# Moving the top-16 score shift from VectorE to GpSimd, with the PSUM staging and TensorE waits that went with it

A Trainium2 kernel in raw Bass, reviewed for correctness before it was run.

## The reference

~~~python
import numpy as np
import jax
import jax.numpy as jnp
def _softmax(x, axis=-1):
    return jax.nn.softmax(x, axis=axis)
def _gelu(x):
    return jax.nn.gelu(x, approximate=True)
def _silu(x):
    return jax.nn.silu(x)
def _sigmoid(x):
    return jax.nn.sigmoid(x)
def _layernorm(x, axis=-1, eps=1e-05):
    m = jnp.mean(x, axis=axis, keepdims=True)
    v = jnp.var(x, axis=axis, keepdims=True)
    return (x - m) / jnp.sqrt(v + eps)
def _scatter_add(tgt, idx, src, axis=0):
    return tgt.at[idx].add(src)
def _segment_sum(src, seg, n):
    return jax.ops.segment_sum(src, seg, n)
kernel_name = 'mk_seq_preln_d1_jaxref_r8_f4f777'
def setup_inputs(seed: int=0):
    np.random.seed(seed)
    _w = jnp.asarray
    def _L0_attn_setup():
        import jax, jax.numpy as jnp
        import numpy as np
        import math
        D = 128
        H = 16
        HEAD_D = D // H
        T = 256
        B = 4
        key = jax.random.key(seed)
        k1, k2, k3 = jax.random.split(key, 3)
        x = jax.random.normal(k1, (B, T, D), dtype=jnp.float32)
        w_attn = jax.random.normal(k2, (D, D + 2 * HEAD_D), dtype=jnp.float32) * (1.0 / math.sqrt(D))
        w_proj = jax.random.normal(k3, (D, D), dtype=jnp.float32) * (1.0 / math.sqrt(D))
        return {'x': x, 'w_attn': w_attn, 'w_proj': w_proj}
    _L0_attn_in = _L0_attn_setup()
    def _L0_ffn_setup():
        import jax, jax.numpy as jnp
        import numpy as np
        DIM = 128
        HEADS = 8
        NUM_EXPERTS = 8192
        NUM_KEYS = 32
        DIM_KEY = 64
        TOPK = 16
        def _rmsnorm(v, g):
            scale = jnp.sqrt(jnp.asarray(v.shape[-1], v.dtype))
            n = jnp.maximum(jnp.linalg.norm(v, axis=-1, keepdims=True), 1e-12)
            return v / n * g * scale
        key = jax.random.key(seed)
        ks = jax.random.split(key, 6)
        B, N = (2, 64)
        x = jax.random.normal(ks[0], (B, N, DIM), dtype=jnp.float32)
        gamma = jnp.ones((DIM,), dtype=jnp.float32)
        wq = jax.random.normal(ks[1], (2 * HEADS * DIM_KEY, DIM), dtype=jnp.float32) * 0.02
        keys = jax.random.normal(ks[2], (HEADS, NUM_KEYS, 2, DIM_KEY), dtype=jnp.float32) * 0.02
        table_down = jax.random.normal(ks[3], (NUM_EXPERTS, DIM), dtype=jnp.float32) * 0.02
        table_up = jax.random.normal(ks[4], (NUM_EXPERTS, DIM), dtype=jnp.float32) * 0.02
        return {'x': x, 'gamma': gamma, 'wq': wq, 'keys': keys, 'table_down': table_down, 'table_up': table_up}
    _L0_ffn_in = _L0_ffn_setup()
    _d = {'L0_attn_x': _L0_attn_in['x'], 'L0_attn_w_attn': _L0_attn_in['w_attn'], 'L0_attn_w_proj': _L0_attn_in['w_proj'], 'L0_ffn_gamma': _L0_ffn_in['gamma'], 'L0_ffn_wq': _L0_ffn_in['wq'], 'L0_ffn_keys': _L0_ffn_in['keys'], 'L0_ffn_table_down': _L0_ffn_in['table_down'], 'L0_ffn_table_up': _L0_ffn_in['table_up']}
    _x0 = _d['L0_attn_x']
    _d['L0_attn_x'] = jax.random.normal(jax.random.fold_in(jax.random.key(seed), 1), (16, 256, 128), dtype=_x0.dtype)
    del _x0
    return _d
def reference(L0_attn_x, L0_attn_w_attn, L0_attn_w_proj, L0_ffn_gamma, L0_ffn_wq, L0_ffn_keys, L0_ffn_table_down, L0_ffn_table_up):
    def _L0_attn_ref(x, w_attn, w_proj):
        import jax, jax.numpy as jnp
        import numpy as np
        import math
        D = 128
        H = 16
        HEAD_D = D // H
        T = 256
        B = 4
        Bv, Tv, _ = x.shape
        qkv = x @ w_attn
        q = qkv[..., :D].reshape(Bv, Tv, H, HEAD_D).transpose(0, 2, 1, 3)
        k = qkv[..., D:D + HEAD_D]
        v = qkv[..., D + HEAD_D:]
        scale = 1.0 / math.sqrt(HEAD_D)
        att = jnp.einsum('bhqd,bkd->bhqk', q, k) * scale
        causal = jnp.tril(jnp.ones((Tv, Tv), dtype=bool))
        att = jnp.where(causal[None, None, :, :], att, -jnp.inf)
        att = jax.nn.softmax(att, axis=-1)
        y = jnp.einsum('bhqk,bkd->bhqd', att, v)
        y = y.transpose(0, 2, 1, 3).reshape(Bv, Tv, D)
        return y @ w_proj
    def _L0_ffn_ref(x, gamma, wq, keys, table_down, table_up):
        import jax, jax.numpy as jnp
        import numpy as np
        DIM = 128
        HEADS = 8
        NUM_EXPERTS = 8192
        NUM_KEYS = 32
        DIM_KEY = 64
        TOPK = 16
        def _rmsnorm(v, g):
            scale = jnp.sqrt(jnp.asarray(v.shape[-1], v.dtype))
            n = jnp.maximum(jnp.linalg.norm(v, axis=-1, keepdims=True), 1e-12)
            return v / n * g * scale
        B, N, D = x.shape
        xn = _rmsnorm(x, gamma)
        gate = xn
        q = gate @ wq.T
        q = q.reshape(B, N, 2, HEADS, DIM_KEY).transpose(2, 0, 1, 3, 4)
        sim = jnp.einsum('pbnhd,hkpd->pbnhk', q, keys)
        sx, ix = jax.lax.top_k(sim[0], TOPK)
        sy, iy = jax.lax.top_k(sim[1], TOPK)
        all_scores = (sx[..., :, None] + sy[..., None, :]).reshape(B, N, HEADS, TOPK * TOPK)
        all_indices = (ix[..., :, None] * NUM_KEYS + iy[..., None, :]).reshape(B, N, HEADS, TOPK * TOPK)
        scores, pk = jax.lax.top_k(all_scores, TOPK)
        indices = jnp.take_along_axis(all_indices, pk, axis=-1)
        wd = table_down[indices]
        wu = table_up[indices]
        h = jnp.einsum('bnd,bnhkd->bnhk', xn, wd)
        h = jax.nn.gelu(h, approximate=False) * jax.nn.softmax(scores, axis=-1)
        out = jnp.einsum('bnhk,bnhkd->bnd', h, wu)
        return out
    x = L0_attn_x
    x = x + _L0_attn_ref(_layernorm(x, axis=-1), L0_attn_w_attn, L0_attn_w_proj)
    x = x + _L0_ffn_ref(_layernorm(x, axis=-1), L0_ffn_gamma, L0_ffn_wq, L0_ffn_keys, L0_ffn_table_down, L0_ffn_table_up)
    return x
_drawn_inputs = setup_inputs
def setup_inputs(seed=0):
    import zlib
    import numpy as np
    out = dict(_drawn_inputs(seed))
    spreads = {'L0_ffn_gamma': (1.0, 0.6)}
    factors = {'L0_ffn_wq': 8.0, 'L0_ffn_keys': 8.0, 'L0_ffn_table_down': 8.0, 'L0_ffn_table_up': 8.0}
    for name, (base, spread) in spreads.items():
        noise = np.random.default_rng([zlib.crc32(name.encode()), seed]).standard_normal(out[name].shape)
        drawn = base * np.exp(spread * noise) if base else spread * noise
        out[name] = jnp.asarray(drawn.astype(out[name].dtype))
    for name, factor in factors.items():
        out[name] = (out[name] * factor).astype(out[name].dtype)
    return out
~~~

## The kernel before

This version passed the check below.

Parts that the change does not touch are left out, as marked.

~~~python
import concourse.bass as bass
from concourse import mybir
from contextlib import ExitStack
FP32 = mybir.dt.float32
BF16 = mybir.dt.bfloat16
FP16 = mybir.dt.float16
INT32 = mybir.dt.int32
ALU = mybir.AluOpType
ACT = mybir.ActivationFunctionType
AX = mybir.AxisListType
P = 128
BATCHES, T, D = 16, 256, 128
TILES = T // P
H, HD = 16, 8
FH, KEYS, DK = 8, 32, 64
EXPERTS = KEYS * KEYS
CH = EXPERTS // P
TOPK = 16
LISTS = 2 * FH
LN_EPS = 1e-5
MASKED = -float(2 ** 100)
LOWEST = -3.0e38
SIM_PEAK = float(2 ** 15)
EXPONENT = 0x7f800000
K_PIECE = (0, 0, 0, 1, 1, 2)
Q_RANGES = ((0, 3), (3, 2), (5, 1))
LOADS = len(K_PIECE) + len(Q_RANGES)
STACK = len(K_PIECE) * HD
RANKED = 8
NEAR_BLOCKS = ((0, 2, 1, 7), (2, 2, 1, 4))
FAR_BLOCK = (4, 4, 1, 2)
NEAR = KEYS + sum(na * nb for _, na, _, nb in NEAR_BLOCKS)
PAIRS = NEAR + FAR_BLOCK[1] * FAR_BLOCK[3] + KEYS
RANK_X, RANK_Y = 23, 31
BANK = 512
ATT_STEPS = 12
WIDE_STEPS = 6
MAX_BANK = (2, 1, 2, 1, 2, 0)
BUFS = 3
LAST = BATCHES - 1
POOL_HEADS = {LAST - 1: 6, LAST: 2}
# ... lines 42 to 45 left out
def build(nc, x, w_attn, w_proj, gamma, wq, keys, down, up, consts, out):
    ctx = ExitStack()
    with ctx:
        def sb(name, shape, dt=FP32):
            return ctx.enter_context(nc.sbuf_tensor(name, shape, dt))
        raised = {}
        def signal(name, per_batch=1):
            sem = ctx.enter_context(nc.semaphore(name))
# ... lines 54 to 59 left out
        q_scratch = nc.dram_tensor("q_scratch", (3, P, T), BF16, kind="Internal").ap()
        SEL = P + 2 * BANK + T
# ... lines 62 to 122 left out
        ranked = sb("ranked", [P, TILES, FH, RANK_Y + RANKED + 1])
        best = ranked[:, :, :, 0:TOPK]
        left = sb("left", [P, TILES, FH, KEYS])
        near = sb("near", [P, FH, NEAR])
        cand = sb("cand", [P, FH, PAIRS])
        size = sb("size", [P, TILES, FH])
        cut = sb("cut", [P, TILES, FH])
        shifted = sb("shifted", [P, TILES, FH, TOPK])
        exps = sb("exps", [P, TILES, FH, TOPK])
        total = sb("total", [P, TILES, FH])
        log_total = sb("log_total", [P, TILES, FH])
# ... lines 134 to 143 left out
        score = [ctx.enter_context(nc.psum_tensor(f"score{n}", [P, EXPERTS], FP32)) for n in range(BUFS)]
        att = [score[2][:, n * BANK:(n + 1) * BANK] for n in range(2)]
        misc = [ctx.enter_context(nc.psum_tensor(f"misc{n}", [P, BANK], FP32)) for n in range(2)]
        weights_in = signal("weights_in")
# ... lines 148 to 197 left out
        unit_step = signal("unit_step", 9)
        sel_made = signal("sel_made")
        cut_scaled = signal("cut_scaled")
        norms_made = signal("norms_made")
        sim_high = signal("sim_high", 2)
        sim_low = signal("sim_low", 2)
        piece_tp = signal("piece_tp", 2)
        piece_t_made = signal("piece_t_made", 2)
        hidden = signal("hidden", 2)
        act_made = signal("act_made", 2)
        KEY_STEPS = LISTS + FH
        SEARCHES = TILES * LISTS
        SUM_STEPS = len(NEAR_BLOCKS) + 3
        PAIR_STEPS = SUM_STEPS + 3 * FH
        size_made = signal("size_made")
        cut_made = signal("cut_made")
        key_step = signal("key_step", TILES * KEY_STEPS)
        top_placed = signal("top_placed")
        first_placed = signal("first_placed")
        pair_step = signal("pair_step", TILES * PAIR_STEPS)
        shifted_made = signal("shifted_made")
        exps_made = signal("exps_made")
        total_made = signal("total_made")
        log_made = signal("log_made")
        lse_step = signal("lse_step")
        scores_made = signal("scores_made", TILES * FH)
        prob_made = signal("prob_made", TILES * FH)
        prob_masked = signal("prob_masked", TILES * FH)
        acc_added = signal("acc_added", TILES * (FH - 1))
        late_added = signal("late_added", 2)
        last_hidden = signal("last_hidden", 2)
        last_act = signal("last_act", 2)
        last_gated = signal("last_gated", 2)
        x2_copied = signal("x2_copied", 16)
        x2_moved = signal("x2_moved", 16)
        xn_kept_in = signal("xn_kept_in", 16)
        acc_tp = signal("acc_tp", 2)
        gated = signal("gated", 2)
        down_made = signal("down_made", 2)
        fin_made = signal("fin_made")
# ... lines 238 to 384 left out
        def _(eng):
            def make_xhat(b):
# ... lines 387 to 390 left out
                if later(b):
                    eng.wait_ge(xhat_tp, at(xhat_tp, b, 0))
                eng.tensor_tensor(xhat[:, :, :], xin[:, :, :], mv1[:, :, 0:1].broadcast_to([P, TILES, D]),
                                  ALU.subtract).then_inc(x_centred, 1)
                eng.wait_ge(rstd1_made, every(rstd1_made, b))
                eng.wait_ge(x_centred, every(x_centred, b))
                eng.tensor_tensor(xhat[:, :, :], xhat[:, :, :], rstd1[:, :].unsqueeze(2).broadcast_to([P, TILES, D]),
                                  ALU.mult).then_inc(xhat_made, 1)
            def qk_low_piece(b):
# ... lines 400 to 402 left out
                    eng.wait_ge(ahead_in, at(ahead_in, b, 0))
                    eng.wait_ge(scratch_in, at(scratch_in, b, 0))
                eng.tensor_tensor(qk_piece[:, 2, :], qk_rest[:, :], qk_piece[:, 1, :],
                                  ALU.subtract).then_inc(qk_low, 1)
            def make_xn(b):
                eng.wait_ge(ln2_step, every(ln2_step, b))
                eng.wait_ge(x2_made, every(x2_made, b))
                if later(b):
                    eng.wait_ge(xn_made, at(xn_made, b, 0))
                if later(b):
                    eng.wait_ge(xn_tp, at(xn_tp, b, 0))
                eng.tensor_tensor(scale2[:, :], bounded[:, :], half_neg[:, :], ALU.pow).then_inc(scale2_made, 1)
                value = held(eng, every(scale2_made, b))
                eng.wait_ge(setup_pool, 1)
                eng.wait_ge(scale2_made, value)
                for j in range(TILES):
                    eng.tensor_scalar(xn[:, j, :], x2[:, j, :], mv2[:, j, 0:1], scale2[:, j:j + 1],
                                      ALU.subtract, ALU.mult).then_inc(xn_made, 1)
            def sim_low_piece(b, j):
                eng.wait_ge(sim_high, at(sim_high, b, j + 1))
                if later(b):
                    eng.wait_ge(piece_tp, at(piece_tp, b, 0))
                v = sim[:, j, :].rearrange("p (h k) -> p h k", h=FH)
                eng.tensor_tensor(pieces[:, j, :, 1, :], v, pieces[:, j, :, 0, :],
                                  ALU.subtract).then_inc(sim_low, 1)
            def add_head(b, j, h):
                last = j * FH + h == FH + POOL_HEADS.get(b, FH) - 1 if isinstance(b, int) else False
                eng.wait_ge(prob_masked, at(prob_masked, b, j * FH + h + 1))
                if h == 1:
                    if later(b):
                        eng.wait_ge(acc_tp, at(acc_tp, b, 0))
                    so_far = prob[:, j * FH, :]
                else:
                    eng.wait_ge(acc_added, at(acc_added, b, j * (FH - 1) + h - 1))
                    so_far = acc[:, j, :]
                eng.tensor_tensor(acc[:, j, :], so_far, prob[:, j * FH + h, :],
                                  ALU.add).then_inc(acc_added, FH - h if last else 1)
            def prologue():
                eng.memset(half_neg[:, :], -0.5).then_inc(setup_pool, 1)
                eng.memset(v_blocks[:, :, :], 0.0).then_inc(setup_pool, 1)
                eng.memset(one_blocks[:, :], 0.0).then_inc(setup_pool, 1)
                eng.memset(all_ones[:, :], 1.0).then_inc(setup_pool, 1)
                eng.wait_ge(setup_pool, 4)
                eng.memset(one_blocks[:, :].rearrange("p (m w) -> p m w", m=4)[:, :, 0:HD],
                           1.0).then_inc(setup_pool, 1)
                make_xhat(0)
                qk_low_piece(0)
                make_xhat(1)
                make_xhat(2)
                qk_low_piece(1)
                eng.wait_ge(unit_step, 3)
                eng.tensor_tensor(unit_inv[:, :], unit[:, :], half_neg[:, 0:1], ALU.pow).then_inc(unit_step, 1)
                make_xn(0)
                qk_low_piece(2)
                sim_low_piece(0, 0)
                sim_low_piece(0, 1)
            def iteration(i, d, f, a, m, p):
                if a:
                    make_xn(i + 1)
                if p:
                    make_xhat(i + 3)
                if f:
                    add_head(i, 0, 1)
                    add_head(i, 0, 2)
                    add_head(i, 0, 3)
                if p:
                    qk_low_piece(i + 3)
                if f:
                    for h in range(4, FH):
                        add_head(i, 0, h)
                if f:
                    for h in range(1, POOL_HEADS.get(i, FH) if isinstance(i, int) else FH):
                        if a and not m and h == 3:
                            sim_low_piece(i + 1, 0)
                            sim_low_piece(i + 1, 1)
                        add_head(i, 1, h)
                if m:
                    sim_low_piece(i + 1, 0)
                    sim_low_piece(i + 1, 1)
            schedule(eng, prologue, iteration)
        @block.scalar
        def _(eng):
            def xhat_back(b):
                eng.wait_ge(xhat_tp, every(xhat_tp, b))
                if later(b):
                    eng.wait_ge(v_made, at(v_made, b, 0))
                eng.activation(xhat_t[:, :], misc[1][:, 0:T], ACT.Copy).then_inc(xhat_t_made, 1)
            def qk_high_piece(b):
                eng.wait_ge(qk_made, every(qk_made, b))
                if later(b):
                    eng.wait_ge(stack_in, at(stack_in, b, 0))
                    eng.wait_ge(ahead_in, at(ahead_in, b, 0))
                    eng.wait_ge(scratch_in, at(scratch_in, b, 0))
                eng.activation(qk_piece[:, 0, :], misc[1][:, :], ACT.Copy).then_inc(qk_high, 1)
            def qk_middle_piece(b):
# ... lines 498 to 505 left out
            def copy_v(b):
# ... lines 507 to 511 left out
                eng.activation(v_blocks[:, :, :].rearrange("p j (m w) -> p j m w", m=4)[:, :, :, 0:HD],
                               v_next[:, :, :].unsqueeze(2).broadcast_to([P, TILES, 4, HD]),
                               ACT.Copy).then_inc(v_copied, 1)
            def max_scores_back(b, w):
                eng.wait_ge(max_scores, at(max_scores, b, w + 1))
                if w == 0 and later(b):
                    eng.wait_ge(max_step, at(max_step, b, 0))
                src = score[MAX_BANK[w]]
                if w < 2:
                    dst = halves[0][:, 8 * w:8 * w + 8, 0, :]
# ... lines 522 to 562 left out
            def fin_back(b):
                eng.wait_ge(down_made, every(down_made, b))
                if later(b):
                    eng.wait_ge(out_stored, at(out_stored, b, 0))
                bank = score[2] if isinstance(b, int) and b == LAST else misc[1]
                eng.activation(fin[:, :, :].rearrange("p j d -> p (j d)"), bank[:, 0:TILES * D],
                               ACT.Copy).then_inc(fin_made, 1)
# ... lines 570 to 593 left out
            def activate(b, j, on=True):
                if j == 0:
                    eng.preload_act_table_set("gelu_and_others")
                eng.wait_ge(hidden, at(hidden, b, 2))
                eng.activation(act_t[:, :, j * P:(j + 1) * P], score[j][:, :].rearrange("p (c t) -> p c t", t=P),
                               ACT.Gelu).then_inc(act_made, 1)
                if j == 1 and on:
                    eng.preload_act_table_set("natural_log_exp_and_others")
            def activate_last(j):
                eng.wait_ge(last_hidden, j + 1)
                eng.wait_ge(av_made, every(av_made, LAST))
                eng.activation(act_last[:, :, j * P:(j + 1) * P], score[2][:, :].rearrange("p (c t) -> p c t", t=P),
                               ACT.Gelu).then_inc(last_act, 1)
                if j == 1:
# ... lines 608 to 612 left out
            def best_exp(b):
                eng.wait_ge(shifted_made, every(shifted_made, b))
                if not later(b):
                    eng.wait_ge(unit_step, 9)
                eng.activation(exps[:, :, :, :].rearrange("p j h k -> p (j h k)"),
                               shifted[:, :, :, :].rearrange("p j h k -> p (j h k)"), ACT.Exp,
                               scale=unit[:, :]).then_inc(exps_made, 1)
            def log_sum(b):
                eng.wait_ge(total_made, every(total_made, b))
                eng.activation(log_total[:, :, :], total[:, :, :], ACT.Ln).then_inc(log_made, 1)
            def pair_probs(b, j, h):
# ... lines 624 to 627 left out
                if later(b):
                    eng.wait_ge(acc_added, at(acc_added, b - 1, j * (FH - 1) + max(h, 1)))
                    if isinstance(b, int) and b == LAST and j == 1 and h >= POOL_HEADS[LAST - 1]:
                        eng.wait_ge(acc_tp, at(acc_tp, b, 0))
                elif g == 0:
                    eng.wait_ge(setup_dve, 3)
                    eng.wait_ge(norms_made, 1)
# ... lines 635 to 670 left out
            def iteration(i, d, f, a, m, p):
# ... lines 672 to 741 left out
                if f:
                    for h in range(FH):
                        pair_probs(i, 1, h)
                        if d and h == (5 if a else 0):
                            fin_back(i - 1)
                elif d:
                    fin_back(i - 1)
            schedule(eng, prologue, iteration)
        @block.vector
        def _(eng):
# ... lines 752 to 765 left out
            def qk_remainder(b):
# ... lines 767 to 770 left out
                eng.tensor_tensor(qk_rest[:, :], misc[1][:, :], qk_piece[:, 0, :],
                                  ALU.subtract).then_inc(qk_rest_made, 1)
            def fold_max(b, first, last):
                if first == 0:
# ... lines 775 to 828 left out
            def sum_pairs(b, j):
# ... lines 830 to 834 left out
                xs = sim[:, j, :].rearrange("p (h a k) -> p h a k", a=2, k=KEYS)[:, :, 0, :]
                eng.tensor_tensor(near[:, :, 0:KEYS], xs, tops_y[:, :, 0:1].broadcast_to([P, FH, KEYS]),
                                  ALU.add).then_inc(pair_step, 1)
                def block(whole, col, a0, na, b0, nb):
                    dst = whole[:, :, col:col + na * nb].rearrange("p h (a b) -> p h a b", b=nb)
                    xs = tops_x[:, :, a0:a0 + na].unsqueeze(3).broadcast_to([P, FH, na, nb])
                    ys = tops_y[:, :, b0:b0 + nb].unsqueeze(2).broadcast_to([P, FH, na, nb])
                    eng.tensor_tensor(dst, xs, ys, ALU.add).then_inc(pair_step, 1)
                    return col + na * nb
                col = KEYS
                for shape in NEAR_BLOCKS:
                    col = block(near, col, *shape)
                if j == 1:
                    eng.wait_ge(pair_step, at(pair_step, b, PAIR_STEPS))
                col = block(cand, col, *FAR_BLOCK)
                eng.tensor_tensor(cand[:, :, col:PAIRS], left[:, j, :, :], first_x.broadcast_to([P, FH, KEYS]),
                                  ALU.add).then_inc(pair_step, 1)
            def select_pairs(b, j):
                n = j * PAIR_STEPS
                value = held(eng, at(pair_step, b, n + len(NEAR_BLOCKS) + 1))
                eng.wait_ge(setup_dve, 1)
                eng.wait_ge(pair_step, value)
                n += SUM_STEPS
                for h in range(FH):
                    eng.max(best[:, j, h, 0:8], near[:, h, :]).then_inc(pair_step, 1)
                for half in range(2):
                    value = held(eng, at(pair_step, b, n + (half + 1) * FH // 2))
                    eng.wait_ge(setup_dve, 1)
                    eng.wait_ge(pair_step, value)
                    for h in range(half * FH // 2, (half + 1) * FH // 2):
                        eng.match_replace(cand[:, h, 0:NEAR], best[:, j, h, 0:8], near[:, h, :],
                                          LOWEST).then_inc(pair_step, 1)
                n += FH
                for half in range(2):
                    value = held(eng, at(pair_step, b, n + (half + 1) * FH // 2))
                    eng.wait_ge(setup_dve, 1)
                    eng.wait_ge(pair_step, value)
                    for h in range(half * FH // 2, (half + 1) * FH // 2):
                        eng.max(best[:, j, h, 8:16], cand[:, h, :]).then_inc(pair_step, 1)
            def shift_best(b):
                firsts = score[0][:, 0:TILES * FH].rearrange("p (j h k) -> p j h k", j=TILES, k=1)
                eng.wait_ge(pair_step, every(pair_step, b))
                if later(b):
                    eng.wait_ge(gated, at(gated, b - 1, 1))
                eng.tensor_copy(firsts, best[:, :, :, 0:1]).then_inc(first_placed, 1)
                eng.wait_ge(first_placed, every(first_placed, b))
                eng.tensor_tensor(shifted[:, :, :, :], best[:, :, :, :],
                                  firsts.broadcast_to([P, TILES, FH, TOPK]), ALU.subtract).then_inc(shifted_made, 1)
            def bound_sizes(b):
                ends = ranked[:, :, :, TOPK - 1:RANK_Y + RANKED:RANKED]
                eng.tensor_reduce(size[:, :, :], ends, AX.X, ALU.add,
                                  apply_absolute_value=True).then_inc(size_made, 1)
            def place_cut(b):
                value = held(eng, every(size_made, b))
                eng.wait_ge(setup_dve, 1)
                eng.wait_ge(size_made, value)
                eng.scalar_tensor_tensor(cut[:, :, :], size[:, :, :], -1.5 * float(2 ** -21), best[:, :, :, TOPK - 1],
                                         ALU.mult, ALU.add).then_inc(cut_made, 1)
            def scale_cut(b):
                value = held(eng, every(cut_made, b))
                eng.wait_ge(setup_dve, 1)
                eng.wait_ge(cut_made, value)
                eng.tensor_scalar(cut[:, :, :], cut[:, :, :], unit[:, :], None, ALU.mult).then_inc(cut_scaled, 1)
            def sum_best(b):
                eng.wait_ge(exps_made, every(exps_made, b))
                eng.tensor_reduce(total[:, :, :], exps[:, :, :, :], AX.X, ALU.add).then_inc(total_made, 1)
            def log_sum_exp(b):
                if later(b):
                    eng.wait_ge(prob_made, at(prob_made, b, 0))
                eng.wait_ge(log_made, every(log_made, b))
                eng.scalar_tensor_tensor(neg_lse[:, :, :], best[:, :, :, 0], neg_unit[:, :],
                                         log_total[:, :, :], ALU.mult, ALU.subtract).then_inc(lse_step, 1)
            def mask(b, j, h):
                g = j * FH + h
                if g == 0:
                    eng.wait_ge(cut_scaled, every(cut_scaled, b))
                eng.wait_ge(prob_made, at(prob_made, b, g + 1))
                eng.scalar_tensor_tensor(prob[:, g, :], score[g % BUFS][:, :], cut[:, j, h:h + 1], prob[:, g, :],
                                         ALU.is_ge, ALU.mult).then_inc(prob_masked, 1)
            def add_late_heads():
# ... lines 915 to 920 left out
            def gate_last(j):
# ... lines 922 to 924 left out
                if j == 0:
                    eng.wait_ge(down_made, at(down_made, LAST, 0))
                    eng.tensor_tensor(gated_t[:, :, toks], score[1][:, :].rearrange("p (c t) -> p c t", t=P),
                                      act_last[:, :, toks], ALU.mult).then_inc(gated, 1)
                    return
                for half in range(2):
# ... lines 931 to 933 left out
            def gate(b, j):
# ... lines 935 to 938 left out
                toks = slice(j * P, (j + 1) * P)
                eng.tensor_tensor(gated_t[:, :, toks], score[j][:, :].rearrange("p (c t) -> p c t", t=P),
                                  act_t[:, :, toks], ALU.mult).then_inc(gated, 1)
            def prologue():
                for stack in (k_ahead, k_stack):
# ... lines 944 to 956 left out
                eng.wait_ge(wkey_made, 1)
                eng.tensor_scalar(wkey[:, :], score[0][:, BANK:2 * BANK], gam[:, 0:1], None,
                                  ALU.mult).then_inc(wkey_read, 1)
                eng.wait_ge(wkey_read, 1)
# ... lines 961 to 963 left out
                eng.wait_ge(norms_made, 1)
                eng.tensor_reduce(unit[:, :], score[0][:, 0:BANK], AX.X, ALU.max).then_inc(unit_step, 1)
                eng.wait_ge(unit_step, 2)
                eng.tensor_scalar(unit[:, :], unit[:, :], 1e-30, D / SIM_PEAK ** 2, ALU.max,
# ... lines 968 to 979 left out
                eng.wait_ge(unit_step, 8)
                eng.tensor_scalar(sel_unit[:, :], sel[:, :], unit[:, :], None, ALU.mult).then_inc(sel_made, 1)
                eng.tensor_scalar(neg_unit[:, :], unit[:, :], -1.0, None, ALU.mult).then_inc(unit_step, 1)
                make_y(0)
                norm_x2(0)
                qk_remainder(2)
                fold_max(1, 0, 6)
            def iteration(i, d, f, a, m, p):
                if f:
                    select_keys(i)
                    sum_pairs(i, 0)
                    select_pairs(i, 0)
                    sum_pairs(i, 1)
                    select_pairs(i, 1)
                if a:
                    make_y(i + 1)
                if d and f:
                    gate(i - 1, 0)
                if f:
                    shift_best(i)
                if a:
                    norm_x2(i + 1)
                if p:
                    ln1(i + 3)
                if f:
                    bound_sizes(i)
                    sum_best(i)
                if d and f:
                    gate(i - 1, 1)
                if m:
                    fold_max(i + 2, 0, 1)
                if f:
                    log_sum_exp(i)
                if m:
                    fold_max(i + 2, 1, 2)
                if f:
                    place_cut(i)
                if m:
# ... lines 1018 to 1030 left out
                if f:
# ... lines 1032 to 1035 left out
                    for h in range(1, FH):
                        mask(i, 1, h)
                if f and not a:
                    add_late_heads()
                    gate_last(0)
# ... lines 1041 to 1043 left out
        def _(eng):
            def fold_keys():
                eng.wait_ge(weights_in, 6 * 16)
                eng.wait_ge(max_kept, every(max_kept, 0))
                for l in range(LISTS):
                    ins = eng.matmul(score[0][:, BANK + l * KEYS:BANK + (l + 1) * KEYS], wqs[:, l * D:(l + 1) * D],
                                     keyt[:, l * KEYS:(l + 1) * KEYS], start=True, stop=True)
                ins.then_inc(wkey_made, 1)
# ... lines 1052 to 1062 left out
                eng.matmul(misc[1][:, 0:T], wa[:, 0:D], xhat_t[:, :], start=True, stop=True)
                eng.matmul(misc[1][:, T:2 * T], wa[:, 2 * HD:D + 2 * HD], xhat_t[:, :],
                           start=True, stop=True).then_inc(qk_made, 1)
                for j in range(TILES):
                    ins = eng.matmul(misc[0][:, j * HD:(j + 1) * HD], xhat_t[:, j * P:(j + 1) * P],
                                     wa[:, D + HD:D + 2 * HD], start=True, stop=True)
                ins.then_inc(v_made, 1)
            def scores_for_max(b, w, d=False):
                if w == 0:
                    eng.wait_ge(ahead_in, every(ahead_in, b))
                    if later(b):
                        eng.wait_ge(att_probs, at(att_probs, b, 0))
                elif w == 1:
                    if d:
                        eng.wait_ge(act_made, every(act_made, b - 3))
                elif w < 5:
                    eng.wait_ge(max_kept, at(max_kept, b, w - 1))
                elif later(b - 1 if isinstance(b, int) else b):
                    eng.wait_ge(shifted_made, every(shifted_made, b - 2))
                for u in (2 * w, 2 * w + 1):
                    bank = score[MAX_BANK[w]][:, (u % 2) * BANK:(u % 2 + 1) * BANK]
                    nh, nk, h0, j = (4, P, 4 * u, 0) if u < 4 else (2, T, 2 * (u - 4), 1)
                    for n in range(nh):
                        eng.matmul(bank[:, n * nk:(n + 1) * nk], q_ahead[:, h0 + n, j * P:(j + 1) * P],
                                   k_ahead[:, 0:nk], start=n == 0, stop=False)
                    late = bank.rearrange("p (n k) -> p n k", k=nk)[:, :, nk - P:nk]
                    ins = eng.matmul(late, ident_bf, mask_q[:, 0:nh, :], start=False, stop=True)
                ins.then_inc(max_scores, 1)
            def max_transpose(b, reader, of_batch):
                eng.wait_ge(max_step, every(max_step, b))
                eng.wait_ge(reader, every(reader, of_batch))
                eng.transpose(misc[0][0:H * TILES, 0:P], neg_max[:, :, :].rearrange("p h j -> p (h j)"),
                              ident[:, :]).then_inc(max_tp, 1)
            def scores_for_probs(b, u):
                if u == 0:
                    eng.wait_ge(stack_in, every(stack_in, b))
                    eng.wait_ge(max_row_in, every(max_row_in, b))
                    if not later(b):
                        eng.wait_ge(ones_in, 16)
                    if isinstance(b, int) and b < 2:
                        eng.wait_ge(max_kept, every(max_kept, b))
                    else:
                        eng.wait_ge(prob_masked, at(prob_masked, b - 2, TILES * FH - 1))
                elif u > 1:
                    eng.wait_ge(att_probs, at(att_probs, b, u - 1))
                bank = att[u % 2]
# ... lines 1109 to 1154 left out
            def hidden_units(b, j, chunks, source):
# ... lines 1156 to 1159 left out
                for c in chunks:
                    ins = eng.matmul(score[j][:, c * P:(c + 1) * P], wdt[:, c * P:(c + 1) * P],
                                     source[:, j * P:(j + 1) * P], start=True, stop=True)
                if chunks[-1] == CH - 1:
                    ins.then_inc(hidden, 1)
            def last_hidden_units(j):
# ... lines 1166 to 1169 left out
                for c in range(CH):
                    ins = eng.matmul(score[2][:, c * P:(c + 1) * P], wdt[:, c * P:(c + 1) * P],
                                     xn_t[:, j * P:(j + 1) * P], start=True, stop=True)
                ins.then_inc(last_hidden, 1)
            def piece_transposes(b, j, reader, value):
                eng.wait_ge(sim_kept, every(sim_kept, b))
                eng.wait_ge(reader, value)
                eng.wait_ge(sim_low, at(sim_low, b, j + 1))
                dst = misc[j][:, :].bitcast(FP16)
                for h in range(FH):
                    ins = eng.transpose(dst[:, h * P:(h + 1) * P],
                                        pieces[:, j, h, :, :].rearrange("p s k -> p (s k)"), ident_h[:, :])
                ins.then_inc(piece_tp, 1)
            def pair_scores(b, j, h, a, m):
                g = j * FH + h
                if h == 0:
                    eng.wait_ge(piece_t_made, at(piece_t_made, b, j + 1))
                    if not later(b):
                        eng.wait_ge(sel_made, 1)
                if g < 2:
                    if m and g == 0:
                        eng.wait_ge(max_kept, every(max_kept, b + 2))
                    elif g == 0:
                        eng.wait_ge(shifted_made, every(shifted_made, b))
                    if later(b):
                        eng.wait_ge(gated, at(gated, b - 1, g + 1))
                    elif g == 1:
                        eng.wait_ge(max_kept, at(max_kept, b + 2, 4))
                elif g == 2 and m:
                    eng.wait_ge(max_kept, at(max_kept, b + 2, 5))
                elif g == 2 and a:
                    eng.wait_ge(att_probs, every(att_probs, b + 1))
                elif g == 2:
                    eng.wait_ge(last_act, 2)
                else:
                    eng.wait_ge(prob_masked, at(prob_masked, b, g - 2))
                for half in range(2):
                    cols = slice(half * BANK, (half + 1) * BANK)
                    ins = eng.matmul(score[g % BUFS][:, cols], pieces_t[:, j, h, :], sel_unit[:, cols],
                                     start=True, stop=True)
                ins.then_inc(scores_made, 1)
            def acc_transposes(b, j, m=False):
# ... lines 1212 to 1216 left out
                for c in range(CH):
                    ins = eng.transpose(score[j][:, c * P:(c + 1) * P], acc[:, j, c * P:(c + 1) * P], ident[:, :])
                ins.then_inc(acc_tp, 1)
            def sum_transposed(banks, part, first, last, sig=None):
                for c in range(CH):
                    bank, col = banks[c * len(banks) // CH], c % (CH // len(banks)) * P
                    opens = first and col % BANK == 0
                    ins = eng.matmul(bank[:, col:col + P], part[:, c * P:(c + 1) * P], ident[:, :],
                                     start=opens, stop=last and (col + P) % BANK == 0)
                if sig is not None:
                    ins.then_inc(sig, 1)
            def sum_late_tile():
# ... lines 1229 to 1231 left out
                for h in heads:
                    sum_transposed([score[1]], prob[:, FH + h, :], h == heads[0], False)
                eng.wait_ge(acc_added, every(acc_added, b))
                sum_transposed([score[1]], acc[:, 1, :], False, True, acc_tp)
            def sum_last_tile(h):
                eng.wait_ge(prob_masked, at(prob_masked, LAST, FH + h + 1))
# ... lines 1238 to 1241 left out
            def finish_last():
                eng.wait_ge(acc_added, at(acc_added, LAST, FH - 1))
                eng.wait_ge(prob_masked, every(prob_masked, LAST))
                for c in range(CH):
                    ins = eng.transpose(score[1][:, c * P:(c + 1) * P], acc[:, 0, c * P:(c + 1) * P], ident[:, :])
                ins.then_inc(acc_tp, 1)
                eng.wait_ge(acc_added, every(acc_added, LAST))
# ... lines 1249 to 1252 left out
                for j in range(TILES):
                    out_of = score[2][:, j * D:(j + 1) * D]
                    for c in range(CH):
                        if j == 0 and c == 0:
                            eng.wait_ge(gated, at(gated, LAST, 1))
                        elif j == 1 and c % (CH // 2) == 0:
                            eng.wait_ge(last_gated, 2 * c // CH + 1)
                        eng.matmul(out_of, gated_t[:, c, j * P:(j + 1) * P], wu[:, c, :], start=c + j == 0, stop=False)
                    eng.matmul(out_of, ident[:, :], x2_kept[:, j, :], start=False,
                               stop=j == TILES - 1).then_inc(down_made, 1)
            def expert_output(b, j, chunks, reader, of_batch):
                if j == 0 and chunks[0] == 0:
                    eng.wait_ge(reader, every(reader, of_batch))
                eng.wait_ge(gated, at(gated, b, j + 1))
                for c in chunks:
                    eng.matmul(misc[1][:, j * D:(j + 1) * D], gated_t[:, c, j * P:(j + 1) * P],
# ... lines 1269 to 1276 left out
            def prologue():
# ... lines 1278 to 1282 left out
                eng.wait_ge(setup_dve, 3)
                keep_busy(score[1], 30)
                for w in range(WIDE_STEPS):
                    scores_for_max(0, w)
                project_qkv(1, xhat_t_made, 1)
                fold_keys()
                max_transpose(0, v_next_made, 1)
                keep_busy(score[1], 16)
                eng.wait_ge(unit_step, 1)
                eng.matmul(score[0][:, 0:BANK], all_ones[:, :], wkey_sq[:, :], start=True,
                           stop=True).then_inc(norms_made, 1)
                for u in range(ATT_STEPS):
# ... lines 1295 to 1312 left out
            def iteration(i, d, f, a, m, p):
# ... lines 1314 to 1317 left out
                for u in range(ATT_STEPS):
                    if a:
                        scores_for_probs(i + 1, u)
                    if d and f:
                        if u < 4 and a:
                            hidden_units(i - 1, 1, range(4 + u, 5 + u), xn_kept)
                        elif u >= 4 and a:
                            hidden_units(i - 1, 0, range(u - 4, u - 3), xn_kept)
                if d and f and not a:
                    hidden_units(i - 1, 1, range(CH), xn_kept)
                    hidden_units(i - 1, 0, range(CH), xn_kept)
                if f and not a:
                    last_hidden_units(0)
                if m:
# ... lines 1332 to 1338 left out
                if d and f:
                    acc_transposes(i - 1, 0)
                if f and not a:
                    last_hidden_units(1)
                if m:
# ... lines 1344 to 1425 left out
def constants():
# ... lines 1427 to 1430 left out
    masks = [np.tile(tri, (1, 4)), np.tile(tri.T, (1, 4))]
# ... lines 1432 to 1439 left out
def kernel(L0_attn_x, L0_attn_w_attn, L0_attn_w_proj, L0_ffn_gamma, L0_ffn_wq, L0_ffn_keys,
# ... lines 1441 to 1457 left out
    args = [nc.dram_tensor(n, a.shape, mybir.dt.from_np(a.dtype), kind="ExternalInput").ap()
            for n, a in arrays.items()]
    out = nc.dram_tensor("out", (BATCHES, T, D), FP32, kind="ExternalOutput").ap()
# ... lines 1461 to 1464 left out
~~~

## The change

The subtraction of each head's best score from its sixteen best scores moves from the busy VectorE queue to GpSimd. GpSimd reads both operands from SBUF, so the copy of the firsts into `score[0]` and the `first_placed` semaphore are no longer needed. TensorE no longer has to wait for `shifted_made` before it reuses `score[0]`; it waits for the previous reader of that bank, the first gate of the batch before. GpSimd does the shift for batch i+1 at the end of iteration i, and for batch 0 at the start of iteration 0.

~~~diff
--- before.py
+++ after.py
@@ -212,9 +212,8 @@
         size_made = signal("size_made")
         cut_made = signal("cut_made")
         key_step = signal("key_step", TILES * KEY_STEPS)
         top_placed = signal("top_placed")
-        first_placed = signal("first_placed")
         pair_step = signal("pair_step", TILES * PAIR_STEPS)
         shifted_made = signal("shifted_made")
         exps_made = signal("exps_made")
         total_made = signal("total_made")
@@ -417,8 +416,13 @@
                 eng.wait_ge(scale2_made, value)
                 for j in range(TILES):
                     eng.tensor_scalar(xn[:, j, :], x2[:, j, :], mv2[:, j, 0:1], scale2[:, j:j + 1],
                                       ALU.subtract, ALU.mult).then_inc(xn_made, 1)
+            def shift_best(b):
+                eng.wait_ge(pair_step, every(pair_step, b))
+                eng.tensor_tensor(shifted[:, :, :, :], best[:, :, :, :],
+                                  best[:, :, :, 0:1].broadcast_to([P, TILES, FH, TOPK]),
+                                  ALU.subtract).then_inc(shifted_made, 1)
             def sim_low_piece(b, j):
                 eng.wait_ge(sim_high, at(sim_high, b, j + 1))
                 if later(b):
                     eng.wait_ge(piece_tp, at(piece_tp, b, 0))
@@ -456,8 +460,10 @@
                 qk_low_piece(2)
                 sim_low_piece(0, 0)
                 sim_low_piece(0, 1)
             def iteration(i, d, f, a, m, p):
+                if f and not d:
+                    shift_best(i)
                 if a:
                     make_xn(i + 1)
                 if p:
                     make_xhat(i + 3)
@@ -475,8 +481,10 @@
                         if a and not m and h == 3:
                             sim_low_piece(i + 1, 0)
                             sim_low_piece(i + 1, 1)
                         add_head(i, 1, h)
+                if a:
+                    shift_best(i + 1)
                 if m:
                     sim_low_piece(i + 1, 0)
                     sim_low_piece(i + 1, 1)
             schedule(eng, prologue, iteration)
@@ -870,17 +878,8 @@
                     eng.wait_ge(setup_dve, 1)
                     eng.wait_ge(pair_step, value)
                     for h in range(half * FH // 2, (half + 1) * FH // 2):
                         eng.max(best[:, j, h, 8:16], cand[:, h, :]).then_inc(pair_step, 1)
-            def shift_best(b):
-                firsts = score[0][:, 0:TILES * FH].rearrange("p (j h k) -> p j h k", j=TILES, k=1)
-                eng.wait_ge(pair_step, every(pair_step, b))
-                if later(b):
-                    eng.wait_ge(gated, at(gated, b - 1, 1))
-                eng.tensor_copy(firsts, best[:, :, :, 0:1]).then_inc(first_placed, 1)
-                eng.wait_ge(first_placed, every(first_placed, b))
-                eng.tensor_tensor(shifted[:, :, :, :], best[:, :, :, :],
-                                  firsts.broadcast_to([P, TILES, FH, TOPK]), ALU.subtract).then_inc(shifted_made, 1)
             def bound_sizes(b):
                 ends = ranked[:, :, :, TOPK - 1:RANK_Y + RANKED:RANKED]
                 eng.tensor_reduce(size[:, :, :], ends, AX.X, ALU.add,
                                   apply_absolute_value=True).then_inc(size_made, 1)
@@ -994,10 +993,8 @@
                 if a:
                     make_y(i + 1)
                 if d and f:
                     gate(i - 1, 0)
-                if f:
-                    shift_best(i)
                 if a:
                     norm_x2(i + 1)
                 if p:
                     ln1(i + 3)
@@ -1077,9 +1074,10 @@
                         eng.wait_ge(act_made, every(act_made, b - 3))
                 elif w < 5:
                     eng.wait_ge(max_kept, at(max_kept, b, w - 1))
                 elif later(b - 1 if isinstance(b, int) else b):
-                    eng.wait_ge(shifted_made, every(shifted_made, b - 2))
+                    if later(b - 2):
+                        eng.wait_ge(gated, at(gated, b - 3, 1))
                 for u in (2 * w, 2 * w + 1):
                     bank = score[MAX_BANK[w]][:, (u % 2) * BANK:(u % 2 + 1) * BANK]
                     nh, nk, h0, j = (4, P, 4 * u, 0) if u < 4 else (2, T, 2 * (u - 4), 1)
                     for n in range(nh):
@@ -1188,10 +1186,8 @@
                         eng.wait_ge(sel_made, 1)
                 if g < 2:
                     if m and g == 0:
                         eng.wait_ge(max_kept, every(max_kept, b + 2))
-                    elif g == 0:
-                        eng.wait_ge(shifted_made, every(shifted_made, b))
                     if later(b):
                         eng.wait_ge(gated, at(gated, b - 1, g + 1))
                     elif g == 1:
                         eng.wait_ge(max_kept, at(max_kept, b + 2, 4))
~~~

## The check

The check is the build for the chip, then a run in the instruction-level simulator with its race detector on. The run must end, and the outputs must be finite and agree with the reference within bounds. The ways it can end:

A. it passes
B. a data race: two accesses to the same memory (SBUF, PSUM or DRAM) that nothing orders, a PSUM bank conflict among them
C. a semaphore race: a wait that different increments can meet, or an increment or clear that is not ordered with a wait and can change what the wait sees
D. deadlock or hang: instructions wait on each other for ever, whether the build finds the cycle, the simulator stops, or the run times out
E. NaN or inf turns up in an output or on the way
F. wrong values: finite, but they differ from the reference by more than the check allows
G. a read of memory that was never written or still holds another tile's data, or an access out of bounds
H. the build refuses the kernel: no space, an operand or instruction that the hardware rules do not allow, or a check of the builder such as low-precision accumulation
I. the chip stops the program with an error

## The review, before the run

**Order that left VectorE with `shift_best` (least trusted).** The old VectorE `shift_best` began with `eng.wait_ge(pair_step, every(pair_step, b))`. That was VectorE's only visible wait for the last eight instructions of `select_pairs(b, 1)`, `eng.max(best[:, j, h, 8:16], cand[:, h, :])`. The waits inside `select_pairs` stop at the match_replace counts. The `if j == 1` wait in `sum_pairs` covers tile 0 only.

The next VectorE reader of those bytes is `bound_sizes`. It reads `ranked[:, :, :, TOPK - 1:RANK_Y + RANKED:RANKED]`, columns 15, 23 and 31. Column 15 is the last element that those maxes write, and `bound_sizes` has no wait of its own.

The deep pipeline makes a same-engine read after write need a semaphore, as the Trainium skill's VectorE page (the DRAIN warning) states. The kernel follows this elsewhere: `place_cut` waits for `size_made`, `scale_cut` for `cut_made`, and `sum_pairs` for `pair_step` before it rewrites `cand`.

By iteration:
- i ≤ 14: `make_y(i + 1)` and `norm_x2(i + 1)` lie between. `norm_x2` presumably waits for `x2_made`, which follows from a later VectorE instruction. In-order completion may then cover the maxes.
- i = 15: `a` and `p` are false, so `make_y`, `norm_x2` and `ln1` vanish. The queue is `select_pairs(15, 1)`, `gate(14, 0)`, `bound_sizes(15)`. The gate should wait for batch 14's activation and transposes, which do not follow from the last maxes of batch 15. VectorE does not wait for its `gated` increment before the reduce.

`sum_best` does recover the order, through `exps_made`, `shifted_made` and `pair_step`, but it is issued after `bound_sizes`. `place_cut` and `log_sum_exp` follow `sum_best` and are covered.

**`shifted`.** GpSimd writes it and ScalarE reads it after `shifted_made`. Overwriting is safe: `pair_step` of b is raised after VectorE's `sum_best(b - 1)` waited for `exps_made`.

**`best` against the next batch.** VectorE rewrites it only after `sum_best(b)`, which implies that GpSimd's read is done. Safe.

**`score[0]`.** Window 5 of `scores_for_max(i + 2)` now waits for `gated, at(gated, b - 3, 1)`, which is `gate(i - 1, 0)`, the last reader once the staging copy is gone. For b = 2 there is no gate. The earlier ScalarE read of batch 1 is covered by `every(max_kept, b)` in `scores_for_probs(1, 0)`. In `pair_scores`, batches 14 and 15 still wait for `gated, at(gated, b - 1, g + 1)`; earlier batches wait for all of `max_kept`. A smaller doubt is where the omitted `top_placed` copy lives. If it is in `score[0]`, batch 0 lost its order too.

**Counts.** `shifted_made` gets one increment per batch: batch 0 from `f and not d`, batches 1 to 15 from `if a`. `pair_step` is 2 × 29 = 58 per batch, raised by VectorE alone. `first_placed` has no visible user left.

**Deadlock.** `shift_best(i + 1)` stands before `sim_low_piece(i + 1)` when `m` holds. Selection needs `sim`, not the low pieces, and `add_head(i, 1, 7)` already put those pieces after the last mask of batch i. A cycle would need an omitted wait from selection back to the piece transposes. In iteration 0 GpSimd's next work, `make_xn(1)`, already needs VectorE work that follows selection.

**Legality and numerics.** No PSUM operand reaches GpSimd. The shapes and dtypes are those VectorE used, GpSimd already uses broadcast inputs, and the fp32 subtraction is the same. Nothing unwritten is read.

The most likely outcome is a reported race on `ranked` between the final maxes and the reduce in `bound_sizes`.

Chances: A 22%, B 63%, C 2%, D 7%, E 1%, F 2%, G 1%, H 1%, I 1%.

Forecast: B.

## The result

The version failed with a data race.

~~~text
RaceCondition: Single-core race (core 0)
READ(ranked) without proper synchronization with prior op WRITE(ranked) which is DVE instruction #2355, but this READ is only synchronized with DVE instructions through #2354.
Prior Instruction I-2933 : DVE Max wait:S[pair_step]>=916 out=[dt.float32@ranked_set+328:[[640, 128], [1, 8]]] in=[dt.float32@cand_set:[[752, 128], [1, 94]]]  update:S[pair_step]++1
Current Instruction I-2947 : DVE TensorReduce out=[dt.float32@size_set:[[16, 128], [1, 16]]] in=[dt.float32@ranked_set+15:[[640, 128], [40, 16], [8, 3]]] op=AluOpType.add axis=AxisListType.X apply_absolute_value=True  update:S[size_made]++1
~~~

## The repair

A later version passed the same check. Against the failing version:

~~~diff
--- before.py
+++ after.py
@@ -874,18 +874,19 @@
                                           LOWEST).then_inc(pair_step, 1)
                 n += FH
                 for half in range(2):
                     value = held(eng, at(pair_step, b, n + (half + 1) * FH // 2))
                     eng.wait_ge(setup_dve, 1)
                     eng.wait_ge(pair_step, value)
                     for h in range(half * FH // 2, (half + 1) * FH // 2):
                         eng.max(best[:, j, h, 8:16], cand[:, h, :]).then_inc(pair_step, 1)
             def bound_sizes(b):
+                eng.wait_ge(pair_step, every(pair_step, b))
                 ends = ranked[:, :, :, TOPK - 1:RANK_Y + RANKED:RANKED]
                 eng.tensor_reduce(size[:, :, :], ends, AX.X, ALU.add,
                                   apply_absolute_value=True).then_inc(size_made, 1)
             def place_cut(b):
                 value = held(eng, every(size_made, b))
                 eng.wait_ge(setup_dve, 1)
                 eng.wait_ge(size_made, value)
                 eng.scalar_tensor_tensor(cut[:, :, :], size[:, :, :], -1.5 * float(2 ** -21), best[:, :, :, TOPK - 1],
                                          ALU.mult, ALU.add).then_inc(cut_made, 1)
~~~

## Why

**The fault.** The change removed VectorE's wait for the last `max` instructions of a batch, and left on VectorE a reader that had depended on it.

Before the change, VectorE's `shift_best` began with `eng.wait_ge(pair_step, every(pair_step, b))`. `bound_sizes` came later in the same queue and had no wait of its own, so it relied on that earlier one. After the change the wait sits in GpSimd's `shift_best`, where it orders GpSimd and not VectorE.

**The arithmetic.** `SUM_STEPS` is 2 + 3 = 5, `PAIR_STEPS` is 5 + 24 = 29, and `TILES * PAIR_STEPS` is 58 per batch. For tile 1 the final loop of `select_pairs` has n = 29 + 5 + 8 = 42. Its two halves wait for 46 and 50 within the batch. These are match_replace counts; the eight maxes raise 51 to 58.

The tool's `S[pair_step]>=916` equals 15 × 58 + 46, so with plain counting per batch it is batch 15, first half. The output offset agrees: a head in `ranked` has 31 + 8 + 1 = 40 columns and a tile has 320, so `ranked_set+328` is tile 1, head 0, column 8. The instruction is `eng.max(best[:, j, h, 8:16], cand[:, h, :])` with j = 1, h = 0.

That max writes elements 328 to 335. The reduce starts at 15 with steps of 40 and 8, so for tile 1, head 0 it reads 335, 343 and 351. Element 335, the sixteenth best score, is the overlap.

**What still ordered the reduce.** The second half waits for 50, which the last match_replace reaches. That fits the message: the read is ordered through #2354, and the first max is #2355. None of the eight maxes is covered.

In iteration 15 `a` and `p` are false, so `make_y`, `norm_x2` and `ln1` are gone. Of the calls left, only `gate(i - 1, 0)` stands between `select_pairs(i, 1)` and `bound_sizes(i)`. Its waits are left out above, but the message shows that they do not cover the maxes. `sum_best` would give the order through `exps_made`, `shifted_made` and `pair_step`, but it is issued after `bound_sizes`.

**The repair.** It is one line, `eng.wait_ge(pair_step, every(pair_step, b))` at the head of `bound_sizes`. For batch 15 that is 928, the count the last max reaches. Only VectorE raises `pair_step`, so the count cannot be met without all eight maxes. All 58 increments come from instructions ahead of the wait in the same queue, so the wait adds no cycle. It is a real ordering, so it cures the fault rather than silencing the checker. The diff has no unrelated lines.

The rest of the change is untouched by the repair and passed with it: the shift on GpSimd, the removal of the `score[0]` staging, and the altered TensorE waits.

**Not settled.** The message names one pair only. Earlier batches were presumably ordered by waits inside `make_y`, `norm_x2` or `ln1`, but those bodies are left out. No run shows whether the simulator's values were wrong in the failing version.

## On a chip

Harm is possible but not shown: the Trainium skill's VectorE page reports stale same-engine reads on trn2 with no semaphore, and a stale sixteenth score would feed `size` and so `cut`. The same page says that one intervening Vector instruction removed the effect in its measurements, and here `gate(14, 0)` stands between the last max and the reduce, so a chip run might well come out right without any guarantee.

## The review in hindsight

The forecast was right, in letter and in cause. The deciding step was to ask what else the moved wait had been protecting: "That was VectorE's only visible wait for the last eight instructions of `select_pairs(b, 1)`". It then found the next VectorE reader, matched column 15 to the last element the maxes write, and saw that `bound_sizes` "has no wait of its own".

Going through the iteration flags was as useful. It singled out i = 15, where `make_y`, `norm_x2` and `ln1` vanish and only the gate is left between, and the tool's count of 916 falls in that batch.

The doubt about a `top_placed` copy in `score[0]` did not come true: the repaired version passed without touching it. It was marked as the smaller doubt and rested on lines left out, so it cost nothing.

## What to carry to other kernels

When an instruction moves to another engine, its waits move with it. List every later instruction on the old engine that was ordered only by those waits, and check each one's operands against the writes the wait covered. Do this for the first and last loop trips separately, because conditional work that supplies the order on middle trips may be absent there. On VectorE, program order alone does not make a read after a write safe, as the Trainium skill's VectorE page says.
